# A change to a kernel

A Trainium2 kernel in raw Bass. Each change is traced through the code before it is run; then its result is given, and at the end why.

## The inputs

The reference program's inputs, by name, type and shape:

~~~text
x: float32 [16, 256, 512]
ctx_2048: float32 [16, 256, 512]
g_xattn: float32 [1]
g_ffn: float32 [1]
L0_xattn_time_decay: float32 [512]
L0_xattn_time_first: float32 [512]
L0_ffn_W1: float32 [2048, 512]
L0_ffn_W2: float32 [512, 2048]
L0_ffn_W3: float32 [2048, 512]
~~~

## The kernel

This version passes the check below. Parts that the changes do not touch are left out, as marked.

~~~python
from contextlib import ExitStack
import numpy as np
import concourse.bass as bass
from concourse import mybir
F32 = mybir.dt.float32
F16 = mybir.dt.float16
BF16 = mybir.dt.bfloat16
I32 = mybir.dt.int32
ALU = mybir.AluOpType
ACT = mybir.ActivationFunctionType
P = 128
B, T, D, H = 16, 256, 512, 2048
TOK = 512
NB = TOK // T
CHUNKS = B * T // TOK
RUNS = CHUNKS + 1
KT = D // P
SLOTS = H // P
ROW = T + 1
JB = T // P
LAG = 2
HBUF = 4
AHEAD = 4
EPS = 1e-5
F16_MAX = 65504.0
RSQRT_MAGIC = float(0x5F3759DF)
NEWTON = 3
LN_STEPS = 2 + 3 * NEWTON
X1_STEPS = 4
TOK_STEPS = LN_STEPS + 1
FIRST_MAX = 74.0
SHIFT = 10.0
WP = 8
PW = H // WP
UNITS = 2 * WP
PS = 8
# ... lines 37 to 42 stand in the diff
TRAWS = 3
WEIGHTS_OF = {1: (0, 0, 0), 2: (0, 2, 0), 3: (0, 2, 1), 4: (1, 2, 0), 5: (1, 0, 0), 6: (1, 2, 1), 7: (1, 0, 1)}
SUM_OF = {5: 0, 6: 1, 7: 2, 3: 3}
PLAIN_OF = {1: (0, 0), 2: (2, 0), 4: (2, 1)}
FIRST_AT = dict(tok=2, tok_norm=3, exps=((4, 0), (4, 2), (5, 0), (5, 2)), weigh=6, scan_b=6, den=7, log=7, scan_a=7,
# ... lines 48 to 55 stand in the diff
        def sb(name, shape, dt):
            return ctx.enter_context(nc.sbuf_tensor(name, shape, dt))
        def ps(name, shape):
            return ctx.enter_context(nc.psum_tensor(name, shape, F32))
        def sem(name):
            return ctx.enter_context(nc.semaphore(name))
        wts = sb("wts", [P, WP, 4, PW // P, KT, P], F16)
        wts_lo = wts[:, :, :, :, :, :].bitcast(BF16)
        w2 = sb("w2", [P, 2, SLOTS, D], F16)
        w2h, w2l = w2[:, 0, :, :], w2[:, 1, :, :].bitcast(BF16)
        xin = sb("xin", [P, KT, TOK], F32)
        x1 = sb("x1", [P, 2, KT, TOK], F32)
        ev = sb("ev", [P, 2, NB * KT, ROW], F32)
        ea, v = ev[:, 0, :, :], ev[:, 1, :, :]
        eb = sb("eb", [P, NB * KT, ROW], F32)
        bv = sb("bv", [P, NB * KT, ROW], F32)
        decays = sb("decays", [P, KT, ROW], F32)
        psum2 = sb("psum2", [P, 2, TOK], F32)
        sum_hi = psum2[:, 1, :].bitcast(F16)[:, 0:TOK]
        sum_lo = psum2[:, 1, :].bitcast(BF16)[:, TOK:]
        wide = sb("wide", [P, 3, TOK], F32)
        var_eps, rstd, newton_tmp = (wide[:, i, :] for i in range(3))
        xn = sb("xn", [P, 2, KT * TOK], F32)
        xnh = [xn[:, par, 0:KT * TOK // 2].bitcast(F16).rearrange("p (k n) -> p k n", k=KT)
               for par in range(2)]
        xnl = [xn[:, par, KT * TOK // 2:].bitcast(BF16).rearrange("p (k n) -> p k n", k=KT)
               for par in range(2)]
        work = sb("work", [P, 8 * TOK], F32)
        sg = work[:, 0:2 * TOK].rearrange("p (b n) -> p b n", b=2)
        hf = work[:, 2 * TOK:4 * TOK].rearrange("p (b n) -> p b n", b=2)
        hh = work[:, 4 * TOK:6 * TOK].bitcast(F16).rearrange("p (b n) -> p b n", b=HBUF)
        hl = work[:, 6 * TOK:8 * TOK].bitcast(BF16).rearrange("p (b n) -> p b n", b=HBUF)
        xt = bv[:, :, :].rearrange("p (b k) t -> p b (k t)", b=NB)[:, :, 0:JB * D]
        xc = eb
        mats = sb("mats", [P, 3 * P + 2 * KT + 2], F32)
        had, across, ident = (mats[:, i * P:(i + 1) * P] for i in range(3))
        td, tf = (mats[:, 3 * P + i * KT:3 * P + (i + 1) * KT] for i in range(2))
# ... lines 93 to 108 left out
        rows = [piece(WP // 2 + q).bitcast(F32) for q in range(QUARTERS)]
# ... lines 110 to 112 left out
        raw = ([psum2[:, :, :].rearrange("p k n -> p (k n)"), wide[:, 0:2, :].rearrange("p k n -> p (k n)")]
               + [r[:, h * unit:(h + 1) * unit] for r in rows for h in range(2)]
# ... lines 115 to 125 left out
        po = ps("po", [P, KT, TOK])
        pg = ps("pg", [P, TOK])
        pl = ps("pl", [P, 2, TOK])
        pst = ps("pst", [P, TOK])
        first_banks = ((pl[:, 0, :], pl[:, 1, :]), (pg[:, :], pst[:, :]))
        chain = (pg[:, 0:T], pl[:, 1, 0:T])
        fifth = (pg[:, T:], pl[:, 1, T:])
        chain_fifth = (pg[:, :], pl[:, 1, :])
        second = (pl[:, 0, 0:T], pl[:, 0, T:])
        turn_banks = ((pst[:, :], pg[:, :]), (pst[:, :], po[:, 2, :]))
        tile_banks = (po[:, 0, :], po[:, 1, :], po[:, 3, :])
# ... lines 137 to 147 left out
        kept = sem("kept")
# ... lines 149 to 156 left out
        transposed, exp_a = sem("transposed"), sem("exp_a")
# ... lines 158 to 187 left out
        def wait(eng, s, count):
            if not isinstance(count, int) or count > 0:
                eng.wait_ge(s, count)
        class Run:
            def __init__(self, r, par=0, stores=0):
# ... lines 193 to 195 left out
                self.rows = slice(r * KT, r * KT + KT) if self.half else slice(0, NB * KT)
# ... lines 197 to 218 left out
                return self.r * of + (k + 1 - 3 * of)
            def is_front(self, r):
                return isinstance(self.r, int) and self.r == r
        def middle_runs(body):
            for r in range(3, 7):
                body(Run(r, 1 - r % 2, (r - 1) // 2))
        def front_of(run):
            return Run(run.r + 1, 1 - run.par, run.stores + run.par)
        def at(j, event):
            return FIRST_AT[event] == j
        units = [(w, p) for p in range(WP) for w in ("w1", "w3")]
        kind_of = {"w1": 0, "w3": 2}
        unit_slot = {0: (8, 9), 1: (10, 11), 3: (12,), 4: (13, 14), 5: (15,)}
        places = (0, 1, 2, 3, 4, 5, 0, 1, 6, 7, 8, 9, 10, 11, 12, 13)
        def uses(n):
            return places[:n + 1].count(places[n])
        def hi_of(n):
            w, p = units[n]
            return wts[:, p, kind_of[w], :, :, :].rearrange("p s k n -> p (s k n)")
        def lo_of(n):
            w, p = units[n]
            return wts_lo[:, p, kind_of[w] + 1, :, :, :].rearrange("p s k n -> p (s k n)")
        def weights(p, i, w, k):
            sums, k0, slot = WEIGHTS_OF[i]
            place = RING + 2 * (p % 2) + sums
            return wts[:, place, 2 * w, slot, k0 + k, :], wts_lo[:, place, 2 * w + 1, slot, k0 + k, :]
        def operand(run, i, k):
            if i in SUM_OF:
                return xsh[run.par][:, SUM_OF[i], k, :], xsl[run.par][:, SUM_OF[i], k, :]
            k0, b = PLAIN_OF[i]
            cols = slice(b * T, b * T + T)
            return xnh[run.par][:, k0 + k, cols], xnl[run.par][:, k0 + k, cols]
        def sum_rows(i):
            return ea[:, 2 * i:2 * i + 2, 1:ROW]
        def plain_rows(k0, b):
            return xc[:, b * KT + k0:b * KT + k0 + 2, 0:T]
        def sum_parts(buf, par, m):
# ... lines 256 to 261 stand in the diff
            lead = 1 if buf is ea or buf is v else 0
            return buf[:, b * KT:(b + 1) * KT, lead:lead + T]
        def channel_rows(buf, run, k):
            lead = 1 if buf is ea or buf is v else 0
            by_batch = buf.rearrange("p (b k) t -> p b k t", b=NB)
            return by_batch[:, run.batches[0]:run.batches[-1] + 1, k, lead:lead + T]
        def batch_cols(buf, b):
            return buf[:, :, b * T:(b + 1) * T]
        def block_of(buf, blk):
            return buf[:, blk // JB, blk % JB * D:blk % JB * D + D]
        block = ctx.enter_context(nc.Block())
        @block.sync
        def _(sp):
            raw_in = {"w1": w1_in, "w3": w3_in}
            def load_unit(n):
                if uses(n) > 1:
                    sp.wait_ge(raw_lo, n - 5)
                elif 2 <= places[n] < 10:
                    sp.wait_ge(slots_mm, KT * (places[n] // 2))
                elif places[n] >= 10:
                    sp.wait_ge(rows_mm, KT * (places[n] // 2 - 2))
                w, p = units[n]
                sp.dma_start(raw[places[n]], raw_in[w][p]).then_inc(raw_loaded[places[n]], 16)
            def load_rows(q):
                sp.dma_start(rows[q], w2_in[q]).then_inc(rows_loaded[q], 16)
            def load_half_tokens(b):
                sp.dma_start(xt[:, b, :], xt_in[0][:, b * JB:(b + 1) * JB, :]).then_inc(xt_half[b], 16)
            def load_half_x(b):
                sp.dma_start(batch_cols(xin, b), batch_cols(x_in[0], b)).then_inc(x_half[b], 16)
            def load_half_v(b):
                sp.dma_start(batch_rows(v, b), v_in[0][:, b * KT:(b + 1) * KT, :]).then_inc(v_half[b], 16)
            def load_v(c):
                sp.wait_ge(num_done, c * KT + KT)
                sp.dma_start(v[:, :, 1:ROW], v_in[c]).then_inc(v_loaded, 16)
            def load_x(c):
                sp.wait_ge(x1_done, c * NB)
                sp.dma_start(xin[:, :, :], x_in[c]).then_inc(x_loaded, 16)
            def load_tokens(c):
# ... lines 300 to 320 left out
            def load_pair(run, p):
                if run.is_front(2) and p < 2:
# ... lines 323 to 327 left out
                if run.is_front(2) and p < PAIRS:
# ... lines 329 to 334 left out
            def put_factors(run):
                sp.wait_ge(tok_chain, run.nth(0, 1) * TOK_STEPS)
                if run.is_front(3):
# ... lines 338 to 347 left out
            def steady(run, more=True, last=False):
                for p in range(PAIRS):
# ... lines 350 to 356 left out
                    if run.is_front(2):
                        for n in LATE_SUMS.get(p, ()):
# ... lines 359 to 438 left out
        def _(pe):
            def transposes(run, m):
                wait(pe, tok_normed, run.done * JB)
                if run.half:
                    bank, per = first_banks[run.r][m], 2
                else:
                    bank, per = pst[:, :], 1
                    if m > 0:
                        pe.wait_ge(exp_a, run.nth(m - 1, KT))
                    else:
                        pe.wait_ge(xn_lo, 4)
                for i in range(per):
                    k = m * per + i
                    for n, blk in enumerate(run.blocks):
                        col = i * T + n * P
                        mm = pe.transpose(bank[:, col:col + P], block_of(xt, blk)[:, k * P:(k + 1) * P], ident)
                mm.then_inc(transposed, 1)
            def turn_x1(b):
                pe.wait_ge(x1_done, b + 1)
                if b == 0:
                    pe.wait_ge(exp_a, 2 * KT)
                else:
                    pe.wait_ge(xn_lo, 2)
                    pe.wait_ge(kept, TILES)
                for i in range(JB):
                    for k in range(KT):
                        col = b * T + i * P
                        mm = pe.transpose(turn_banks[b][i][:, k * P:(k + 1) * P], x1[:, 0, k, col:col + P], ident)
                    mm.then_inc(x1_turned, 1)
            def turn_xn(b):
                pe.wait_ge(x1_normed, JB * b + JB)
                for m in range(2):
                    for i in range(2):
                        for n in range(JB):
                            k, col = 2 * m + i, i * T + n * P
                            mm = pe.transpose(turn_banks[b][m][:, col:col + P],
                                              block_of(xt, b * JB + n)[:, k * P:(k + 1) * P], ident)
                    mm.then_inc(xn_turned, 1)
            def mean_full(run):
                pe.wait_ge(chan_sum, run.nth_full(0, 2))
                pe.wait_ge(exp_a, run.nth(KT - 1, KT))
                pe.matmul(pst[:, :], ones[:, :], psum2[:, 0, :], start=True, stop=True).then_inc(stat_mean, 1)
            def stat_of_parts(run, which, done):
                pe.wait_ge(part_lo, run.nth_rows(which, 2))
                if which == 1:
                    pe.wait_ge(centred, run.nth_full(1, NB))
                pe.matmul(pst[:, :], ones_16[:, :], sum_hi, start=True, stop=False)
                pe.matmul(pst[:, :], ones_16[:, :], sum_lo, start=False, stop=True).then_inc(done, 1)
            def var_full(run):
                pe.wait_ge(chan_sum, run.nth_full(1, 2))
                pe.wait_ge(centred, run.nth_full(1, NB))
# ... lines 490 to 499 stand in the diff
                pe.wait_ge(kept, i // KT * KT + KT)
                wait(pe, w2_lo, i - 2)
                pe.matmul(tile_banks[i % 3], had, mixed[i // KT][:, (i % KT) * TOK:(i % KT + 1) * TOK],
                          start=True, stop=False, skip_group_check=True).then_inc(rows_mm, 1)
            def less_hi(i):
                pe.wait_ge(w2_clamped, i + 1)
                if i == 0:
                    pe.wait_ge(minus_set, 1)
                pe.matmul(tile_bank(i), minus[:, :], tile_home(w2h, i), start=False, stop=True,
                          skip_group_check=True).then_inc(neg_mm, 1)
            def up(run, j, w, bank, freed, uses, done):
                wait(pe, freed, run.tile(j - uses))
                p, slot, cols = j // (PW // P), j % (PW // P), run.cols(j)
                for k in range(KT):
                    hi, lo = wts[:, p, 2 * w, slot, k, :], wts_lo[:, p, 2 * w + 1, slot, k, :]
                    nh, nl = xnh[run.par][:, k, cols], xnl[run.par][:, k, cols]
                    pe.matmul(bank[:, 0:run.n(j)], hi, nh, start=(k == 0), stop=False)
                    pe.matmul(bank[:, 0:run.n(j)], hi, nl, start=False, stop=False)
                    mm = pe.matmul(bank[:, 0:run.n(j)], lo, nh, start=False, stop=(k == KT - 1))
                mm.then_inc(done, 1)
            def down_tile(j, d):
                b = j % HBUF
                acc, h, l = po[:, d, :], hh[:, b, :], hl[:, b, :]
                pe.matmul(acc, w2h[:, j, d * P:d * P + P], h, start=(j == 0), stop=False, skip_group_check=True)
                pe.matmul(acc, w2h[:, j, d * P:d * P + P], l, start=False, stop=False, skip_group_check=True)
                return pe.matmul(acc, w2l[:, j, d * P:d * P + P], h, start=False, stop=(j == SLOTS - 1),
                                 skip_group_check=True)
            def down_product(run, j):
                pe.wait_ge(hid_hi, run.tile(j))
                pe.wait_ge(hid_lo, run.tile(j))
                if j == 0:
                    pe.wait_ge(w2_lo, TILES)
                    pe.wait_ge(xn_lo, 4)
                for d in range(KT):
                    mm = down_tile(j, d)
                mm.then_inc(down, 1)
            def front_at(j, place):
                for m, spot in enumerate(FIRST_AT["exps"]):
                    if spot == (j, place):
                        transposes(Run(2), m)
                if at((j, place), "mean"):
                    mean_full(Run(2))
                if at((j, place), "var"):
                    var_full(Run(2))
            def ups(run, j):
                if j % (PW // P) == 0:
# ... lines 546 to 551 stand in the diff
                ups(run, j)
                up(run, j, 1, pl[:, j % 2, :], hidden, 2, lin)
            def ffn(run):
                pe.wait_ge(xn_hi, run.nth(1, 2))
                pe.wait_ge(xn_lo, run.nth(1, 2))
                for j in range(SLOTS):
                    ups(run, j)
                    front_at(j, 0)
                    up(run, j, 1, pl[:, j % 2, :], hidden, 2, lin)
                    front_at(j, 1)
                    if j == 0:
                        for i in range(13, TILES):
                            less_hi(i)
                    if j >= LAG:
                        down_product(run, j - LAG)
                    front_at(j, 2)
            def part(run, p, i, w, bank, start, stop):
                for k in range(2):
                    hi, lo = weights(p, i, w, k)
                    ah, al = operand(run, i, k)
                    pe.matmul(bank, hi, ah, start=(start and k == 0), stop=False, skip_group_check=True)
                    pe.matmul(bank, hi, al, start=False, stop=False, skip_group_check=True)
                    mm = pe.matmul(bank, lo, ah, start=False, stop=(stop and k == 1), skip_group_check=True)
                return mm
            def high_downs(run, p, slot):
                b, j = 2 * ((p - 1) % 2) + slot, 2 * ((p - 1) % PAIRS) + slot
                for d in range(KT):
                    start = p == 1 and slot == 1
                    if start:
                        pe.wait_ge(final, run.nth_full(d, KT))
                    pe.matmul(po[:, d, :], w2h[:, j, d * P:d * P + P], hh[:, b, :], start=start, stop=False,
                              skip_group_check=True)
                    pe.matmul(po[:, d, :], w2l[:, j, d * P:d * P + P], hh[:, b, :], start=False, stop=False,
                              skip_group_check=True)
            def low_downs(p, done):
                b, j = 2 * ((p - 1) % 2), 2 * ((p - 1) % PAIRS)
                for d in range(KT):
                    pe.matmul(po[:, d, :], w2h[:, j + 1, d * P:d * P + P], hl[:, b + 1, :], start=False, stop=False,
                              skip_group_check=True)
                    pe.matmul(po[:, d, :], w2h[:, j, d * P:d * P + P], hl[:, b, :], start=False,
                              stop=((p - 1) % PAIRS == PAIRS - 1), skip_group_check=True).then_inc(done, 1)
            def pair(run, p, front):
                g = run.pair(p)
                begun = run.is_front(2) and p == 0
# ... lines 596 to 606 left out
                if front and p == 6:
# ... lines 608 to 636 left out
                if front and p == 4:
# ... lines 638 to 643 left out
            def pairs(run, front=True):
                for p in range(PAIRS):
                    pair(run, p, front)
# ... lines 647 to 708 left out
            pairs(last, front=False)
# ... lines 710 to 715 left out
        def _(act):
# ... lines 717 to 721 left out
            def exps(run, m):
# ... lines 723 to 726 left out
                for k in range(m * per, m * per + per):
# ... lines 728 to 732 left out
                    act.activation(channel_rows(ea, run, k), src, ACT.Exp,
                                   bias=bias[:, k:k + 1]).then_inc(exp_a, 1)
            def exps_in_place(run):
                act.wait_ge(shifted, run.nth_rows(1, NB))
                for k in range(KT):
                    act.activation(channel_rows(ea, run, k), channel_rows(ea, run, k), ACT.Exp,
                                   bias=bias[:, k:k + 1]).then_inc(exp_a, 1)
# ... lines 740 to 746 left out
            def logs(run):
                act.wait_ge(den_done, run.nth(KT - 1, KT))
                act.activation(ea[:, run.rows, 1:ROW], eb[:, run.rows, 0:T], ACT.Ln).then_inc(log_done, 1)
            def inverses(run):
                act.wait_ge(log_done, run.nth(0, 1))
                act.activation(ea[:, run.rows, 1:ROW], ea[:, run.rows, 1:ROW], ACT.Exp,
                               scale=-1.0).then_inc(inv_done, 1)
# ... lines 754 to 767 left out
                act.activation(ea[:, :, 1:ROW], xc[:, :, 0:T], ACT.Square).then_inc(squared, 1)
            def rstd_guess(run):
                act.wait_ge(newton, run.nth_full(0, X1_STEPS))
                act.activation(rstd, var_eps, ACT.Ln).then_inc(rstd_log, 1)
            def rstd_begin(run):
                act.wait_ge(rstd_log, run.nth_full(0, 1))
                act.activation(rstd, rstd, ACT.Exp, scale=-0.5).then_inc(rstd_first, 1)
            def blocks_ready(run):
                if run.is_front(2):
                    act.wait_ge(raw_lo, UNITS)
                    act.wait_ge(lin, Run(1).tile(7))
                    act.wait_ge(plain_put[3], 16)
                elif run.is_front(3):
                    act.wait_ge(lin, Run(1).tile(SLOTS - 1))
                    act.wait_ge(wsum_lo, UNITS)
                else:
                    act.wait_ge(product[4][1], run.pair(-PAIRS))
            def plain_hi(run, b):
                act.wait_ge(normed, run.nth_full(b, NB))
                if b == 0:
                    act.copy(batch_cols(xnh[run.par], 0), batch_rows(xc, 0)).then_inc(blocks_hi, 1)
                else:
                    act.copy(xnh[run.par][:, 2:4, T:], plain_rows(2, 1)).then_inc(blocks_hi, 1)
            def sums_hi(run, m):
                act.wait_ge(xsum, run.nth_full(2 * m + 1, TERMS))
                act.copy(sum_parts(xsh, run.par, m), ea[:, 4 * m:4 * m + 4, 1:ROW]).then_inc(blocks_hi, 1)
            def silu(run, j):
                act.wait_ge(gate, run.tile(j))
                wait(act, hidden, run.tile(j - 2))
                act.activation(sg[:, j % 2, 0:run.n(j)], pg[:, 0:run.n(j)], ACT.Silu).then_inc(gated, 1)
            def unit_hi(n):
                act.wait_ge(raw_loaded[places[n]], 16 * uses(n))
                if units[n][1] * 2 >= WP:
                    act.wait_ge(slots_mm, TILES)
                    act.wait_ge(raw_lo, 6 if n < 12 else 12)
                act.copy(hi_of(n), raw[places[n]]).then_inc(raw_hi, 1)
            def keep(i):
# ... lines 805 to 811 stand in the diff
            def tile_lo(i):
                act.wait_ge(neg_mm, i + 1)
                act.copy(tile_home(w2l, i), tile_bank(i)).then_inc(w2_lo, 1)
            def ffn(run):
                ahead = Run(2, 1)
                for j in range(SLOTS):
                    silu(run, j)
                    if j == 0:
                        for i in range(13, TILES):
                            tile_lo(i)
                    for n in unit_slot.get(j, ()):
                        unit_hi(n)
                    if at(j, "tok_norm"):
                        tok_normalise(ahead)
                    for m, spot in enumerate(FIRST_AT["exps"]):
                        if spot[0] == j:
                            exps(ahead, m)
                    if at(j, "scan_b"):
                        token_share(ahead, ea, scan_b, own_b)
                    if at(j, "log"):
                        logs(ahead)
                    if at(j, "scan_a"):
                        token_share(ahead, v, scan_a, own_a)
                    if at(j, "inv"):
                        inverses(ahead)
                    if at(j, "square"):
                        squares(ahead)
                    if at(j, "rsqrt"):
                        rstd_guess(ahead)
                        rstd_begin(ahead)
                    if at(j, "norm"):
                        blocks_ready(ahead)
                        plain_hi(ahead, 0)
                sums_hi(ahead, 0)
                sums_hi(ahead, 1)
                plain_hi(ahead, 1)
            def keep_first(run, p):
                g = run.pair(p)
                for w in range(2):
                    if run.is_front(2) and p == 0:
                        act.wait_ge(lin, Run(1).tile(5))
                        act.wait_ge(plain_put[2], 16)
                    else:
                        act.wait_ge(joined, g * 6 - 2)
                    act.wait_ge(product[5][w], g + 1)
                    act.copy(early1[:, w, :], chain_fifth[w]).then_inc(kept1, 1)
            def keep_sixth(run, p):
                g = run.pair(p)
                for w in range(2):
                    if not (run.is_front(2) and p == 0):
                        act.wait_ge(joined, g * 6 - 1 + w)
                    act.wait_ge(product[6][w], g + 1)
                    act.copy(early6[:, w, :], chain[w]).then_inc(kept6, 1)
            def pair_silu(run, p, of, slot, b):
                g, cols = run.pair(p), slice(b * T, b * T + T)
                src = sg[:, slot, cols]
                act.wait_ge(joined, g * 6 + of)
                if (slot, b) == (0, 1):
                    act.wait_ge(product[4][0], g + 1)
                    if run.is_front(2) and p == 0:
                        act.wait_ge(hidden, Run(1).tile(SLOTS - 1))
                    else:
                        act.wait_ge(pair_hidden, g * 3)
                    src = chain[0]
                act.activation(sg[:, slot, cols], src, ACT.Silu, scale=(1.0, -1.0)[slot]).then_inc(acted, 1)
            def pairs(run, front=True):
                ahead = front_of(run)
                for p in range(PAIRS):
                    keep_first(run, p)
                    if front and p == 6:
                        rstd_begin(ahead)
                    keep_sixth(run, p)
                    if run.is_front(2) and p == 1:
                        token_share(ahead, ea, scan_b, own_b)
                    if run.is_front(2) and p == 2:
# ... lines 887 to 893 stand in the diff
                    if front and p == 7:
                        sums_hi(ahead, 0)
                        sums_hi(ahead, 1)
                        plain_hi(ahead, 1)
                    pair_silu(run, p, 1, 0, 0)
                    pair_silu(run, p, 3, 1, 1)
                    pair_silu(run, p, 5, 1, 0)
# ... lines 901 to 906 stand in the diff
                        blocks_ready(ahead)
                        plain_hi(ahead, 0)
            a, b = Run(0), Run(1)
            act.wait_ge(mats_loaded, 16)
            act.activation(exp_td, td, ACT.Exp).then_inc(cst_exp, 1)
            act.activation(gt[:, :], gates, ACT.Tanh).then_inc(cst_tanh, 1)
            act.wait_ge(cst_exp, 1)
            act.activation(decay, exp_td, ACT.Exp, scale=-1.0).then_inc(cst_decay, 1)
            tok_normalise(a)
            keep(0)
            for m in range(2):
                exps(a, m)
            act.wait_ge(limited, 1)
            act.activation(weight, tfc, ACT.Exp).then_inc(cst_weight, 1)
            keep(1)
            tok_normalise(b)
            keep(2)
            for m in range(2):
                exps(b, m)
            keep(3)
            logs(a)
            inverses(a)
            keep(4)
            tile_hi(0)
            unit_hi(0)
            keep(5)
            tile_lo(0)
            for i in range(1, 3):
                tile_hi(i)
            keep(6)
            unit_hi(1)
            tile_lo(1)
            unit_hi(2)
            keep(7)
            unit_hi(3)
            tile_lo(2)
            keep(8)
# ... lines 944 to 959 left out
            inverses(b)
# ... lines 961 to 989 left out
            pairs(Run(8, 1, 3), front=False)
        @block.vector
        def _(dve):
# ... lines 993 to 1047 left out
            def weigh(run):
# ... lines 1049 to 1052 left out
                dve.wait_ge(exp_a, run.nth(KT - 1, KT))
                dve.tensor_copy(ev[:, :, run.rows, 0:1], ev[:, :, run.rows, 1:2]).then_inc(first, 1)
# ... lines 1055 to 1080 left out
            def with_share(run, buf, states, owned, done):
                dve.wait_ge(owned, run.nth_full(KT - 1, KT))
                dve.tensor_tensor(states[:, run.rows, 0:T], buf[:, run.rows, 1:ROW], states[:, run.rows, 0:T],
                                  ALU.add).then_inc(done, KT)
            def over(run):
                dve.wait_ge(inv_done, run.nth(0, 1))
                dve.tensor_tensor(eb[:, run.rows, 0:T], eb[:, run.rows, 0:T], ea[:, run.rows, 1:ROW],
# ... lines 1088 to 1092 left out
                if run.half:
                    over_last(run, run.r)
            def over_last(run, b):
                dve.wait_ge(over_done, run.nth(0, 1))
                dve.wait_ge(y0_done, run.before + (1 if run.half else b + 1))
                dve.scalar_tensor_tensor(out=batch_rows(bv, b), in0=batch_rows(eb, b), scalar=-2.0,
                                         in1=batch_rows(bv, b), op0=ALU.add,
                                         op1=ALU.mult).then_inc(y_done, 1)
            def residual(run, b):
                if run.is_front(2):
# ... lines 1103 to 1134 left out
            def var_plus_eps(run):
                if run.is_front(2):
# ... lines 1137 to 1139 left out
            def refine(run):
                dve.wait_ge(rstd_first, run.nth_full(0, 1))
                dve.tensor_tensor(newton_tmp, rstd, rstd, ALU.mult).then_inc(newton, 1)
                dve.wait_ge(newton, run.nth_full(1, X1_STEPS))
                dve.scalar_tensor_tensor(out=newton_tmp, in0=newton_tmp, scalar=-0.5, in1=var_eps, op0=ALU.mult,
                                         op1=ALU.mult).then_inc(newton, 1)
                dve.wait_ge(newton, run.nth_full(2, X1_STEPS))
                dve.scalar_tensor_tensor(out=rstd, in0=newton_tmp, scalar=1.5, in1=rstd, op0=ALU.add,
                                         op1=ALU.mult).then_inc(newton, 1)
# ... lines 1149 to 1179 left out
            def times_lin(run, j):
# ... lines 1181 to 1183 left out
                wait(dve, hid_lo, run.tile(j - 2))
                dve.tensor_tensor(hf[:, j % 2, run.cols(j)], sg[:, j % 2, 0:n], pl[:, j % 2, 0:n],
# ... lines 1186 to 1218 left out
            def finish(c, par, d, done, count):
                dve.wait_ge(done, count)
                dve.scalar_tensor_tensor(out=x1[:, par, d, :], in0=po[:, d, :], scalar=gt[:, 1:2],
# ... lines 1222 to 1229 left out
            def weight_parts(n):
                dve.wait_ge(traw_loaded[n % TRAWS], 16 * (n // TRAWS + 1))
                if n < 2:
                    dve.wait_ge(lin, Run(1).tile(3))
                    dve.wait_ge(plain_put[1], 16)
                else:
                    dve.wait_ge(sums_put[n % 2], 16 * (n // 2))
                dve.tensor_scalar(tout[n % 2][:, 0:KT * PW], traw[n % TRAWS], F16_MAX, -F16_MAX, ALU.min,
                                  ALU.max).then_inc(wsum_hi, 1)
                dve.wait_ge(wsum_hi, n + 1)
                dve.tensor_tensor(tout[n % 2][:, KT * PW:].bitcast(BF16), traw[n % TRAWS], tout[n % 2][:, 0:KT * PW],
                                  ALU.subtract).then_inc(wsum_lo, 1)
            def ffn(run):
                ahead = Run(2, 1)
                for j in range(SLOTS):
# ... lines 1245 to 1253 left out
                        with_share(ahead, ea, eb, own_b, den_done)
                    if at(j, "scan_a"):
                        scan(ahead, v, bv, scan_a)
                    if at(j, "num"):
                        with_share(ahead, v, bv, own_a, num_done)
                    if at(j, "over"):
                        over(ahead)
                        for b in range(NB):
                            over_last(ahead, b)
                    hidden_tile(run, j)
                    if j == SLOTS - 1:
                        plain_lo(ahead, 0)
                        sums_lo(ahead, 0)
                    hidden_lo(run, j)
                    if at(j, "resid"):
                        residual(ahead, 0)
                        residual(ahead, 1)
                        channel_sum(ahead, 0)
                    if at(j, "centre"):
                        centre(ahead)
                    for n in unit_slot.get(j, ()):
                        unit_lo(n)
                    if at(j, "rsqrt"):
                        var_plus_eps(ahead)
                    for n in SUMS_AT.get(j, ()):
                        weight_parts(n)
                    if at(j, "sum_var"):
                        channel_sum(ahead, 1)
                    if at(j, "next_tok"):
                        tok_moments_of(Run(3, 0))
                    if at(j, "rsqrt"):
                        refine(ahead)
                    if at(j, "norm"):
                        sum_blocks(ahead)
                sums_lo(ahead, 1)
                plain_lo(ahead, 1)
            def join(run, p, i, w, other, slot, b):
                done = product[2][1] if i == 2 else product[7][w] if i == 7 else product[4][w]
                dve.wait_ge(done, run.pair(p) + 1)
                bank = second[w] if i == 2 else chain[w] if i == 7 else fifth[w]
                dve.tensor_tensor((sg, hf)[w][:, slot, b * T:b * T + T], bank, other, ALU.add).then_inc(joined, 1)
            def pairs(run, front=True, more=True):
                ahead = front_of(run)
                for p in range(PAIRS):
                    g = run.pair(p)
                    begun = run.is_front(2) and p == 0
                    if p == 1:
                        for d in range(KT):
                            finish(run.r - 2, 1 - run.par, d, pair_down, run.pair(0) * KT + (d + 1))
                    if front and p == 0:
                        scale(ahead)
                    if front and p == 1:
                        scan(ahead, ea, eb, scan_b)
                    if front and p == 2:
                        scan(ahead, v, bv, scan_a)
                        if not run.is_front(2):
                            with_token(ahead, v, bv, scan_a, num_done, range(0, 2))
# ... lines 1311 to 1317 stand in the diff
                        centre(ahead)
                    if front and p == 6:
# ... lines 1320 to 1326 stand in the diff
                        sums_lo(ahead, 0)
                    if run.is_front(2):
                        for n in LATE_SUMS.get(p, ()):
                            if n not in BETWEEN[p]:
                                weight_parts(n)
                    if begun:
                        dve.wait_ge(hid_lo, Run(1).tile(SLOTS - 1))
                    else:
                        dve.wait_ge(pair_lo, g * 2)
                    dve.wait_ge(kept1, g * 2 + 2)
                    join(run, p, 2, 0, early1[:, 0, 0:T], 0, 0)
                    join(run, p, 2, 1, early1[:, 1, 0:T], 0, 0)
                    join(run, p, 7, 0, early1[:, 0, T:], 1, 1)
                    join(run, p, 7, 1, early1[:, 1, T:], 1, 1)
                    if front and p == 0:
                        weigh(ahead)
                    if run.is_front(2) and p == 1:
                        with_share(ahead, ea, eb, own_b, den_done)
# ... lines 1345 to 1358 stand in the diff
                        plain_lo(ahead, 1)
                    if run.is_front(2):
                        for n in BETWEEN.get(p, ()):
                            weight_parts(n)
                    dve.wait_ge(kept6, g * 2 + 2)
                    join(run, p, 3, 0, early6[:, 0, :], 1, 0)
                    join(run, p, 3, 1, early6[:, 1, :], 1, 0)
                    dve.wait_ge(acted, g * 4 + 1)
                    dve.wait_ge(joined, g * 6 + 2)
                    dve.tensor_tensor(hf[:, 0, 0:T], sg[:, 0, 0:T], hf[:, 0, 0:T], ALU.mult).then_inc(pair_hidden, 1)
                    dve.wait_ge(acted, g * 4 + 3)
                    dve.wait_ge(joined, g * 6 + 6)
                    dve.scalar_tensor_tensor(out=hf[:, 1, :], in0=sg[:, 1, :], scalar=-1.0, in1=hf[:, 1, :],
                                             op0=ALU.mult, op1=ALU.mult).then_inc(pair_hidden, 1)
                    if begun:
                        dve.wait_ge(down, Run(1).down(SLOTS - LAG - 1))
                    else:
                        dve.wait_ge(pair_down, g * KT)
                    high(p, 1, g * 3 + 2)
                    dve.wait_ge(acted, g * 4 + 4)
                    dve.wait_ge(product[4][1], g + 1)
                    dve.tensor_tensor(hf[:, 0, T:], sg[:, 0, T:], chain[1], ALU.mult).then_inc(pair_hidden, 1)
                    high(p, 0, g * 3 + 3)
            def high(p, slot, made):
                dve.wait_ge(pair_hidden, made)
                dve.tensor_scalar(hh[:, 2 * (p % 2) + slot, :], hf[:, slot, :], F16_MAX, -F16_MAX, ALU.min,
                                  ALU.max).then_inc(pair_hi, 1)
            a, b = Run(0), Run(1)
            tok_moments_of(a)
            dve.wait_ge(mats_loaded, 16)
            dve.tensor_scalar(tfc, tf, FIRST_MAX, -FIRST_MAX, ALU.min, ALU.max).then_inc(limited, 1)
            dve.wait_ge(limited, 1)
            dve.tensor_scalar(bias, tfc, -1.0, 0.0, ALU.mult, ALU.min).then_inc(limited, 1)
            dve.wait_ge(limited, 2)
            dve.tensor_scalar(bias, bias, SHIFT, None, ALU.add).then_inc(biases, 1)
            tok_moments_of(b)
            dve.wait_ge(cst_tanh, 1)
            dve.tensor_scalar(gt[:, 0:1], gt[:, 0:1], -1.0, None, ALU.mult).then_inc(gains, 1)
            dve.tensor_scalar(gt[:, 1:2], gt[:, 1:2], float(np.sqrt(0.5)), None, ALU.mult).then_inc(gains, 1)
            weigh(a)
            scan(a, ea, eb, scan_b)
            with_token(a, ea, eb, scan_b, den_done)
            scan(a, v, bv, scan_a)
            with_token(a, v, bv, scan_a, num_done)
# ... lines 1403 to 1432 left out
            pairs(Run(8, 1, 3), front=False)
# ... lines 1434 to 1436 left out
        def _(pool):
            raw_in = {"w1": w1_in, "w3": w3_in}
            def channel_sum(run, which):
                if which == 0:
                    pool.wait_ge(x1_done, run.done)
                    wait(pool, stat_var, run.nth_full(-1, 1))
# ... lines 1443 to 1467 left out
            def copy_group(g):
                rows, sums = group(g)
                for w in range(2):
                    pool.dma_start(sums[w], rows[w]).then_inc(summed[g][w], 16)
            def add_first(g):
                rows, sums = group(g)
                for w in range(2):
                    pool.wait_ge(summed[g][w], 16)
                    pool.dma_start(sums[w].rearrange("q (s n) -> q s n", s=2)[:, :, 0:unit // 4],
                                   rows[w].rearrange("q (b n) -> q b n", b=4)[:, 2:4, :],
# ... lines 1478 to 1497 left out
            def pairs(run, front=True):
                ahead = front_of(run)
                for p in range(PAIRS):
                    g = run.pair(p)
                    if front and p == 4:
                        channel_sum(ahead, 0)
                    if front and p == 5:
# ... lines 1505 to 1510 left out
                    for slot in (1, 0):
                        b = 2 * (p % 2) + slot
                        if run.is_front(2) and p == 0:
# ... lines 1514 to 1552 left out
            pairs(Run(8, 1, 3), front=False)
def kernel(x, ctx_2048, g_xattn, g_ffn, L0_xattn_time_decay, L0_xattn_time_first,
# ... lines 1555 to 1569 left out
    w2 = np.asarray(L0_ffn_W2).reshape(QUARTERS, KT * BLOCKS, PS, SLOTS, P).transpose(0, 3, 2, 1, 4).reshape(
# ... lines 1571 to 1576 left out
    across = np.kron(had[0:SLOTS, 0:SLOTS], np.eye(PS, dtype=np.float32)) / np.float32(32)
    gates = np.broadcast_to(np.concatenate([np.asarray(g_xattn), np.asarray(g_ffn)]), (P, 2))
    mats = np.concatenate([had, across, np.eye(P, dtype=np.float32), per_channel, gates], axis=1)
# ... lines 1580 to 1593 left out
~~~

## The check

Each version is built for the chip and then run in the instruction-level simulator with its race detector on. The run must end, and the outputs must be finite and agree with the reference within bounds. A version can fail by a data race, a semaphore race, a deadlock, NaN or inf, wrong values, a read of memory that it has not written, or a refusal by the build. The simulator fills memory that was never written with NaN and refuses most reads of bytes that still belong to an earlier tile.

## Change 1, to the kernel above

~~~diff
--- before.py
+++ after.py
@@ -37,6 +37,7 @@
 QUARTERS = D // P
 TILES = QUARTERS * KT
 BLOCKS = 4
+OTHER_BANK = (3, 5, 7, 9, 11)
 PAIRS = SLOTS // 2
 RING = 4
 TERMS = 4
@@ -48,8 +49,8 @@
                 num=8, inv=8, over=9, resid=9, mean=(11, 1), centre=10, square=11,
                 sum_var=11, var=(13, 0), rsqrt=13, norm=14, next_tok=12)
 SUMS_AT = {5: (0, 1), 8: (2,), 9: (3,), 10: (4,), 11: (5,), 12: (6,), 13: (7,)}
-LATE_SUMS = {0: (8,), 1: (9,), 2: (10,), 3: (11,), 4: (12, 13), 5: (14, 15)}
-BETWEEN = {0: (), 1: (), 2: (10,), 3: (11,), 4: (13,), 5: (15,)}
+LATE_SUMS = {0: (8,), 1: (9,), 2: (), 3: (11,), 4: (12, 13), 5: (14, 15)}
+BETWEEN = {0: (), 1: (9,), 2: (), 3: (11,), 4: (13,), 5: (15,)}
 GROUPS = ((0, 2), (2, 4), (4, 6), (6, 8))
 def flamingo_block(nc, xt_in, x_in, v_in, w1_in, w3_in, w2_in, mats_in, stage, up_sums, factor_rows, out):
     with ExitStack() as ctx:
@@ -256,6 +257,8 @@
             return buf[par][:, 2 * m:2 * m + 2, :, :].rearrange("p i k t -> p (i k) t")
         def tile_home(w, i):
             return w[:, (i % KT) * KT:(i % KT + 1) * KT, (i // KT) * P:(i // KT + 1) * P]
+        def slots_bank(i):
+            return pl[:, 1, :] if i in OTHER_BANK else po[:, 2, :]
         def tile_bank(i):
             return tile_banks[i % 3].rearrange("p (s d) -> p s d", s=KT)
         def batch_rows(buf, b):
@@ -490,10 +493,12 @@
                 pe.matmul(pst[:, :], ones[:, :], psum2[:, 0, :], start=True, stop=True).then_inc(stat_var, 1)
             def mix_slots(i):
                 pe.wait_ge(rows_loaded[i // KT], 16)
-                wait(pe, kept, i)
+                if i == OTHER_BANK[0]:
+                    pe.wait_ge(exp_a, KT)
+                wait(pe, kept, i - 1 if OTHER_BANK[0] <= i <= OTHER_BANK[-1] + 1 else i)
                 for g in range(BLOCKS):
                     col = (i % KT * BLOCKS + g) * P
-                    mm = pe.matmul(po[:, 2, g * P:(g + 1) * P], rows[i // KT][:, col:col + P], across,
+                    mm = pe.matmul(slots_bank(i)[:, g * P:(g + 1) * P], rows[i // KT][:, col:col + P], across,
                                    start=True, stop=True)
                 mm.then_inc(slots_mm, 1)
             def mix_rows(i):
@@ -546,6 +551,8 @@
                     pe.wait_ge(raw_lo, 2 * (j * P // PW) + 2)
                 up(run, j, 0, pg, gated, 1, gate)
             def ahead(run, j):
+                if j == 1:
+                    pe.wait_ge(kept, OTHER_BANK[-1] + 1)
                 if j == 0:
                     pe.wait_ge(xn_hi, 2)
                     pe.wait_ge(xn_lo, 2)
@@ -805,7 +812,7 @@
                 act.wait_ge(slots_mm, i + 1)
                 home = mixed[i // KT].rearrange("p (s g e) -> p g s e", s=SLOTS, e=PS)
                 act.copy(home[:, i % KT * BLOCKS:(i % KT + 1) * BLOCKS, :, :],
-                         po[:, 2, :].rearrange("p (g s e) -> p g s e", g=BLOCKS, e=PS)).then_inc(kept, 1)
+                         slots_bank(i).rearrange("p (g s e) -> p g s e", g=BLOCKS, e=PS)).then_inc(kept, 1)
             def tile_hi(i):
                 act.wait_ge(rows_mm, i + 1)
                 act.copy(tile_home(w2h, i), tile_bank(i)).then_inc(w2_hi, 1)
@@ -887,7 +894,7 @@
                         token_share(ahead, v, scan_a, own_a)
                     if front and p == 0:
                         exps_in_place(ahead)
-                    if front and p == 2:
+                    if front and p == 2 and not run.is_front(2):
                         inverses(ahead)
                     if front and p == 5:
                         squares(ahead)
@@ -901,6 +908,8 @@
                     pair_silu(run, p, 5, 0, 1)
                     if front and p == 1:
                         logs(ahead)
+                    if run.is_front(2) and p == 2:
+                        inverses(ahead)
                     if front and p == 5:
                         rstd_guess(ahead)
                     if front and p == 6:
@@ -1311,7 +1320,6 @@
                     if front and p == 3:
                         over(ahead)
                         over_last(ahead, 0)
-                        over_last(ahead, 1)
                     if front and p == 4:
                         residual(ahead, 1)
                     if front and p == 5:
@@ -1320,7 +1328,6 @@
                         var_plus_eps(ahead)
                         if more:
                             tok_moments_of(front_of(ahead))
-                        refine(ahead)
                     if front and p == 7:
                         sum_blocks(ahead)
                         plain_lo(ahead, 0)
@@ -1345,14 +1352,17 @@
                     elif front and p == 1:
                         with_token(ahead, ea, eb, scan_b, den_done)
                     if run.is_front(2) and p == 2:
+                        weight_parts(10)
                         with_share(ahead, v, bv, own_a, num_done)
                     elif front and p == 2:
                         with_token(ahead, v, bv, scan_a, num_done, range(2, 4))
                     if front and p == 3:
+                        over_last(ahead, 1)
                         residual(ahead, 0)
                     if front and p == 4:
                         sum_parts_of(ahead)
                     if front and p == 6:
+                        refine(ahead)
                         normalise(ahead)
                     if front and p == 7:
                         sums_lo(ahead, 1)
~~~

### Trace

1. Hunks in order.
 - `OTHER_BANK = (3, 5, 7, 9, 11)` is new.
 - `LATE_SUMS[2]` goes from `(10,)` to `()`. `BETWEEN[1]` becomes `(9,)` and `BETWEEN[2]` becomes `()`.
 - `slots_bank(i)` gives `pl[:, 1, :]` for the five listed tiles and `po[:, 2, :]` otherwise.
 - `mix_slots` gets a wait on `exp_a` at i=3, a `kept` count lower by one for i=3..12, and the new bank.
 - `ahead` gets `kept >= 12` at j=1.
 - `keep` reads `slots_bank(i)`.
 - ScalarE: for Run(2), `inverses` at p=2 moves behind the four `pair_silu` calls.
 - VectorE: `over_last(ahead, 1)` at p=3 and `refine` at p=6 move behind the first four joins, and `weight_parts(10)` at p=2 is called explicitly.

2. Bank reuse in `mix_slots`. Is every earlier reader of the bank finished?
 - i=3 writes pl bank 1 after `kept >= 2`. That bank's earlier use is `first_banks[0][1]`, read by `exps(a, 1)`. The wait `exp_a >= 4` covers all four exponentials of Run(0).
 - i=4 writes po bank 2 after `kept >= 3`, so keep(2), its last reader, is done.
 - i=5 waits for `kept >= 4`, so keep(3) is done with pl bank 1.
 - i=11 waits for 10, so keep(9) is done.
 - i=12 waits for 11, and keep(10) was the last reader of po bank 2.
 - i=13 waits for 13, so keep(12) is done. Tiles 14 and 15 follow the old rule.
 Each reader and writer now in flight together use different banks, which meets the Trainium skill's PSUM rule of guarding by bank.

3. Can the new `exp_a` wait block? ScalarE issues keep(0), exps(a), then keep(1). The unchanged mix_slots(2) already waits for `kept >= 2`, which stands behind exps(a). So the transposes of Run(0) must precede mix_slots(2) on TensorE, and mix_slots(3) adds no new edge backwards. Closed.

4. Does keep(i-1), now concurrent with mix_slots(i), disturb `rows`? Under the old order keep(i-1) had finished before mix_slots(i) read its rows. The bytes that keep(i-1) writes therefore could not be those rows, or the old values would already have been wrong. The `slots_mm` and `kept` counts still rise by one per tile in the same order.

5. Next user of pl bank 1: `ahead(run, 1)` writes `pl[:, 1, :]`. `kept >= 12` covers keep(11), the last reader from the list. The wait could block if that call preceded mix_slots(11) on TensorE, or if keep(11) stood on ScalarE behind work that needs that call. The calls are in omitted lines, so this stays a small open point.

6. Is `inverses` at p=2 late enough to block someone? Its consumer is `over` at p=3, through `inv_done`. ScalarE's silus of p=2 need joins and products of p=2, none of which needs `inv_done`. VectorE's p=2 ends after `acted >= g*4+4`, then p=3 waits for `inv_done`, and ScalarE reaches `inverses` directly after those silus. `ea` has no printed reader between. Closed.

7. `over_last(ahead, 1)` still follows `over` and `over_last(ahead, 0)`, so `y_done` counts keep their order, and `residual(ahead, 1)` comes at p=4. The joins now before it wait for `kept1` and products, neither printed as depending on `y_done`. Closed.

8. `refine` at p=6 waits for `rstd_first`. ScalarE issues keep_first(6), rstd_begin, keep_sixth(6). The joins before `refine` need only `kept1` and products. `var_plus_eps` still comes at the head of p=6 and feeds rstd_guess, while normalise follows `refine`. No cycle.

9. Order of `weight_parts` on VectorE for Run(2):
 - p=0 does 8 early.
 - p=1 skips 9 early and does it through `BETWEEN`.
 - p=2 does 10 explicitly after the first joins.
 - p=3 does 11 between.
 - p=4 does 12 early, 13 between.
 - p=5 does 14 early, 15 between.
 The order 8..15 is intact, so `wait_ge(wsum_hi, n + 1)` counts correctly on this engine.

10. Who else reads `LATE_SUMS`? The SP stream in `steady` has
 `if run.is_front(2): for n in LATE_SUMS.get(p, ()):`
 followed by omitted lines. Does that loop still visit n=10? Before, the trips were 8; 9; 10; 11; 12, 13; 14, 15. Now p=2 gives `()`, so the trips are 8; 9; none; 11; 12, 13; 14, 15. No SP hunk in the diff adds n=10 back, whereas VectorE got its explicit call.

11. What must that loop supply? `weight_parts(n)` waits for
 `dve.wait_ge(traw_loaded[n % TRAWS], 16 * (n // TRAWS + 1))` and, from n=2,
 `dve.wait_ge(sums_put[n % 2], 16 * (n // 2))`.
 These are DMA completions, and the per-n SP loop is the visible issuer-side counterpart. If its body stores the parts of n, the even semaphore needs stores 0, 2, 4, 6, 8, 10 before n=12: `sums_put[0] >= 16 * 6 = 96`. Without store 10 the count is 80 when weight_parts(12) comes at p=4. Store 12 cannot lift it to 96, because it needs the output of weight_parts(12).

12. If the body instead loads raw parts three ahead, trip 10 loads 13. weight_parts(13) then needs `traw_loaded[1] >= 16 * 5 = 80` and finds 64. If it loads part n itself, weight_parts(10) needs `traw_loaded[1] >= 64` and finds 48. Each natural reading of the body leaves VectorE waiting for ever. The exact body is omitted, which is the remaining uncertainty.

13. Effect on the others: VectorE stuck at p=4 of Run(2) issues no later joins. ScalarE's silus wait for `joined`, and TensorE waits for `pair_hi` results further on. No printed line gives an alternative increment.

14. Weighing: the bank change, the lowered `kept` counts and the moved vector steps all close on printed lines. The dropped SP trip for n=10 is met on every schedule and starves a semaphore count that `weight_parts` requires. The forecast is a hang in the pairs of Run(2), most likely at `weight_parts(12)` with 80 against 96.

Verdict before the run: it deadlocks (chance of passing: 8 in 100).

### Result

The version deadlocked.

~~~text
DeadlockException: Deadlock detected!
simulate(): machine quiescent with 46 timeline(s) still parked — deadlock:
  core 0 I-10769: parked on SemWait { wait: SyncWait { sync_type: semaphore, id: 208, ant_name: Some("sums_put0"), wait_mode: sem_ge_imm, wait_value: Some(96), wait_reg: None }, receive_overhead_ns: 7 }
  core 0 I-13139: parked on SemWait { wait: SyncWait { sync_type: semaphore, id: 246, ant_name: Some("pair_hi"), wait_mode: sem_ge_imm, wait_value: Some(9), wait_reg: None }, receive_overhead_ns: 35 }
  core 0 I-1988: parked on SemWait { wait: SyncWait { sync_type: semaphore, id: 243, ant_name: Some("joined"), wait_mode: sem_ge_imm, wait_value: Some(27), wait_reg: None }, receive_overhead_ns: 29 }
[cut]
~~~

## Trying a fix

Steps 10 and 11 hold: the first line, `sums_put0` at 96, is the wait of `weight_parts(12)`, short because `LATE_SUMS[2]` is empty. The repair restores the sync engine's trip 10 while VectorE's explicit call stays its only one. The message is cut after three of 46 entries.

~~~diff
--- before.py
+++ after.py
@@ -50,6 +50,6 @@
                 sum_var=11, var=(13, 0), rsqrt=13, norm=14, next_tok=12)
 SUMS_AT = {5: (0, 1), 8: (2,), 9: (3,), 10: (4,), 11: (5,), 12: (6,), 13: (7,)}
-LATE_SUMS = {0: (8,), 1: (9,), 2: (), 3: (11,), 4: (12, 13), 5: (14, 15)}
-BETWEEN = {0: (), 1: (9,), 2: (), 3: (11,), 4: (13,), 5: (15,)}
+LATE_SUMS = {0: (8,), 1: (9,), 2: (10,), 3: (11,), 4: (12, 13), 5: (14, 15)}
+BETWEEN = {0: (), 1: (9,), 2: (10,), 3: (11,), 4: (13,), 5: (15,)}
 GROUPS = ((0, 2), (2, 4), (4, 6), (6, 8))
 def flamingo_block(nc, xt_in, x_in, v_in, w1_in, w3_in, w2_in, mats_in, stage, up_sums, factor_rows, out):
@@ -1368,5 +1368,5 @@
                         sums_lo(ahead, 1)
                         plain_lo(ahead, 1)
-                    if run.is_front(2):
+                    if run.is_front(2) and p != 2:
                         for n in BETWEEN.get(p, ()):
                             weight_parts(n)
~~~

The sync engine again visits 8 to 15, so the even stores can reach 96 before part 12. VectorE skips 10 in its early loop through `BETWEEN[2]` and in its later loop through `p != 2`, so it runs once, before `with_share`. The open risks are an order on the sync engine in left-out lines and a fault in the later moves of `refine` or `over_last`, which the hang could hide. Both look small. Chance of passing: 83 in 100.

The patched version passed the check.

The pass confirms that the restored trip supplies the missing count in the simulator; the patched version was not run on a chip. Cause and forecast state as fact that the trip feeds `sums_put0`, a guess at the left-out loop body that the runs now support. The patch cures the fault. It gives up only the emptied entries for p=2 and keeps the early `weight_parts(10)`. Neither hunk was tested alone.

## Why change 1 failed

The deciding rule is the code's: a wait needs increments that some queue issues. Before the change the entry 10 in `LATE_SUMS[2]` drove the trip in `steady` on SP. VectorE skipped 10 in its own loop over `LATE_SUMS`, because `BETWEEN[2]` held it, and called `weight_parts(10)` from its loop over `BETWEEN`. The direct call replaced only VectorE's call; nothing replaced the trip on SP. A chip would hang too (not run); the Trainium skill, "Debugging Trainium Hangs", names unsatisfiable semaphore waits as a cause.

The trace in hindsight. Step 10 decided it by following `LATE_SUMS` to its second reader on SP; step 11 did the count and named the wait that parked.

Step 8 is false in "need only `kept1` and products": the code also has `dve.wait_ge(pair_lo, g * 2)` before those joins at p=6. The deadlock does not turn on it. Step 14 goes too far in "all close on printed lines": step 5 rests on left-out calls and leaves the order of `ahead` open.

Steps 10 to 12 rested on the left-out loop body. The results support step 11's store. The deadlock refutes step 12's case "loads part n itself", since VectorE got past `weight_parts(10)` and reached the wait of part 12. Whether the trip also loads 13 stays open. Step 5's open point about `ahead` is eased by the patched version, which keeps the `kept` wait and passes, in the simulator only.

To carry over. When a table entry is emptied and replaced by a direct call on one engine, find every other queue that loops over the same table, and recount the semaphores those trips feed.
